# DLRM tower: the first batch tile's pair products start before the last picked table, with a new step order and new PSUM homes for that pick and for tile 0's layers 2 and 3

A Trainium2 kernel in raw Bass, reviewed for correctness before it was run.

## The reference

~~~python
import numpy as np
import jax
import jax.numpy as jnp
def _softmax(x, axis=-1):
    return jax.nn.softmax(x, axis=axis)
def _gelu(x):
    return jax.nn.gelu(x, approximate=True)
def _silu(x):
    return jax.nn.silu(x)
def _sigmoid(x):
    return jax.nn.sigmoid(x)
def _layernorm(x, axis=-1, eps=1e-05):
    m = jnp.mean(x, axis=axis, keepdims=True)
    v = jnp.var(x, axis=axis, keepdims=True)
    return (x - m) / jnp.sqrt(v + eps)
def _scatter_add(tgt, idx, src, axis=0):
    return tgt.at[idx].add(src)
def _segment_sum(src, seg, n):
    return jax.ops.segment_sum(src, seg, n)
kernel_name = 'mk_dlrm_tower_d1_rec_r8_4334e6'
def setup_inputs(seed: int=0):
    np.random.seed(seed)
    _w = jnp.asarray
    def _rec_inputs():
        import jax
        import jax.numpy as jnp
        _tk = jax.random.key(seed)
        dense_ctx = jax.random.normal(jax.random.fold_in(_tk, 190), (512, 16), jnp.float32)
        ids = jnp.stack([jax.random.randint(jax.random.fold_in(_tk, 200 + f), (512,), 0, v, jnp.int32) for f, v in enumerate([125000, 12500, 12500, 1250, 12500, 1000, 12500, 1250, 1250, 12500, 1000, 12500, 1000, 1250, 12500, 1250, 1250, 1250, 1250, 12500, 1250, 1250, 1250, 1000, 1000, 1000, 1250])], axis=1)
        tbl_0 = 0.05 * jax.random.normal(jax.random.fold_in(_tk, 500 + 0), (125000, 128), jnp.float32)
        tbl_1 = 0.05 * jax.random.normal(jax.random.fold_in(_tk, 500 + 1), (12500, 128), jnp.float32)
        tbl_2 = 0.05 * jax.random.normal(jax.random.fold_in(_tk, 500 + 2), (12500, 128), jnp.float32)
        tbl_3 = 0.05 * jax.random.normal(jax.random.fold_in(_tk, 500 + 3), (1250, 128), jnp.float32)
        tbl_4 = 0.05 * jax.random.normal(jax.random.fold_in(_tk, 500 + 4), (12500, 128), jnp.float32)
        tbl_5 = 0.05 * jax.random.normal(jax.random.fold_in(_tk, 500 + 5), (1000, 128), jnp.float32)
        tbl_6 = 0.05 * jax.random.normal(jax.random.fold_in(_tk, 500 + 6), (12500, 128), jnp.float32)
        tbl_7 = 0.05 * jax.random.normal(jax.random.fold_in(_tk, 500 + 7), (1250, 128), jnp.float32)
        tbl_8 = 0.05 * jax.random.normal(jax.random.fold_in(_tk, 500 + 8), (1250, 128), jnp.float32)
        tbl_9 = 0.05 * jax.random.normal(jax.random.fold_in(_tk, 500 + 9), (12500, 128), jnp.float32)
        tbl_10 = 0.05 * jax.random.normal(jax.random.fold_in(_tk, 500 + 10), (1000, 128), jnp.float32)
        tbl_11 = 0.05 * jax.random.normal(jax.random.fold_in(_tk, 500 + 11), (12500, 128), jnp.float32)
        tbl_12 = 0.05 * jax.random.normal(jax.random.fold_in(_tk, 500 + 12), (1000, 128), jnp.float32)
        tbl_13 = 0.05 * jax.random.normal(jax.random.fold_in(_tk, 500 + 13), (1250, 128), jnp.float32)
        tbl_14 = 0.05 * jax.random.normal(jax.random.fold_in(_tk, 500 + 14), (12500, 128), jnp.float32)
        tbl_15 = 0.05 * jax.random.normal(jax.random.fold_in(_tk, 500 + 15), (1250, 128), jnp.float32)
        tbl_16 = 0.05 * jax.random.normal(jax.random.fold_in(_tk, 500 + 16), (1250, 128), jnp.float32)
        tbl_17 = 0.05 * jax.random.normal(jax.random.fold_in(_tk, 500 + 17), (1250, 128), jnp.float32)
        tbl_18 = 0.05 * jax.random.normal(jax.random.fold_in(_tk, 500 + 18), (1250, 128), jnp.float32)
        tbl_19 = 0.05 * jax.random.normal(jax.random.fold_in(_tk, 500 + 19), (12500, 128), jnp.float32)
        tbl_20 = 0.05 * jax.random.normal(jax.random.fold_in(_tk, 500 + 20), (1250, 128), jnp.float32)
        tbl_21 = 0.05 * jax.random.normal(jax.random.fold_in(_tk, 500 + 21), (1250, 128), jnp.float32)
        tbl_22 = 0.05 * jax.random.normal(jax.random.fold_in(_tk, 500 + 22), (1250, 128), jnp.float32)
        tbl_23 = 0.05 * jax.random.normal(jax.random.fold_in(_tk, 500 + 23), (1000, 128), jnp.float32)
        tbl_24 = 0.05 * jax.random.normal(jax.random.fold_in(_tk, 500 + 24), (1000, 128), jnp.float32)
        tbl_25 = 0.05 * jax.random.normal(jax.random.fold_in(_tk, 500 + 25), (1000, 128), jnp.float32)
        tbl_26 = 0.05 * jax.random.normal(jax.random.fold_in(_tk, 500 + 26), (1250, 128), jnp.float32)
        _rk = jax.random.fold_in(_tk, 7)
        W_top1 = 0.0521996 * jax.random.normal(jax.random.fold_in(_tk, 801), (367, 512), jnp.float32)
        W_top2 = 0.0441942 * jax.random.normal(jax.random.fold_in(_tk, 802), (512, 256), jnp.float32)
        W_top3 = 0.0625 * jax.random.normal(jax.random.fold_in(_tk, 803), (256, 1), jnp.float32)
        b_top1 = jnp.zeros((512,), jnp.float32)
        b_top2 = jnp.zeros((256,), jnp.float32)
        return (dense_ctx, ids, tbl_0, tbl_1, tbl_2, tbl_3, tbl_4, tbl_5, tbl_6, tbl_7, tbl_8, tbl_9, tbl_10, tbl_11, tbl_12, tbl_13, tbl_14, tbl_15, tbl_16, tbl_17, tbl_18, tbl_19, tbl_20, tbl_21, tbl_22, tbl_23, tbl_24, tbl_25, tbl_26, W_top1, b_top1, W_top2, b_top2, W_top3)
    dense_ctx, ids, tbl_0, tbl_1, tbl_2, tbl_3, tbl_4, tbl_5, tbl_6, tbl_7, tbl_8, tbl_9, tbl_10, tbl_11, tbl_12, tbl_13, tbl_14, tbl_15, tbl_16, tbl_17, tbl_18, tbl_19, tbl_20, tbl_21, tbl_22, tbl_23, tbl_24, tbl_25, tbl_26, W_top1, b_top1, W_top2, b_top2, W_top3 = _rec_inputs()
    def _L0_rec_setup():
        import jax, jax.numpy as jnp
        import numpy as np
        NUM_FEATURES = 27
        EMBED_DIM = 128
        BATCH = 4096
        key = jax.random.key(seed)
        inputs = jax.random.normal(key, (BATCH, NUM_FEATURES, EMBED_DIM), dtype=jnp.float32)
        return {'inputs': inputs}
    _L0_rec_all = _L0_rec_setup()
    _L0_rec_in = {k: v for k, v in _L0_rec_all.items() if k in ()}
    del _L0_rec_all
    return {'dense_ctx': dense_ctx, 'ids': ids, 'tbl_0': tbl_0, 'tbl_1': tbl_1, 'tbl_2': tbl_2, 'tbl_3': tbl_3, 'tbl_4': tbl_4, 'tbl_5': tbl_5, 'tbl_6': tbl_6, 'tbl_7': tbl_7, 'tbl_8': tbl_8, 'tbl_9': tbl_9, 'tbl_10': tbl_10, 'tbl_11': tbl_11, 'tbl_12': tbl_12, 'tbl_13': tbl_13, 'tbl_14': tbl_14, 'tbl_15': tbl_15, 'tbl_16': tbl_16, 'tbl_17': tbl_17, 'tbl_18': tbl_18, 'tbl_19': tbl_19, 'tbl_20': tbl_20, 'tbl_21': tbl_21, 'tbl_22': tbl_22, 'tbl_23': tbl_23, 'tbl_24': tbl_24, 'tbl_25': tbl_25, 'tbl_26': tbl_26, 'W_top1': W_top1, 'b_top1': b_top1, 'W_top2': W_top2, 'b_top2': b_top2, 'W_top3': W_top3}
def reference(dense_ctx, ids, tbl_0, tbl_1, tbl_2, tbl_3, tbl_4, tbl_5, tbl_6, tbl_7, tbl_8, tbl_9, tbl_10, tbl_11, tbl_12, tbl_13, tbl_14, tbl_15, tbl_16, tbl_17, tbl_18, tbl_19, tbl_20, tbl_21, tbl_22, tbl_23, tbl_24, tbl_25, tbl_26, W_top1, b_top1, W_top2, b_top2, W_top3):
    import jax
    import jax.numpy as jnp
    def _L0_rec_ref(inputs):
        import jax, jax.numpy as jnp
        import numpy as np
        NUM_FEATURES = 27
        EMBED_DIM = 128
        BATCH = 4096
        interactions = jnp.einsum('bnd,bmd->bnm', inputs, inputs)
        n = inputs.shape[1]
        i, j = jnp.triu_indices(n, k=1)
        return interactions[:, i, j]
    e = jnp.stack([tbl_0[ids[:, 0]], tbl_1[ids[:, 1]], tbl_2[ids[:, 2]], tbl_3[ids[:, 3]], tbl_4[ids[:, 4]], tbl_5[ids[:, 5]], tbl_6[ids[:, 6]], tbl_7[ids[:, 7]], tbl_8[ids[:, 8]], tbl_9[ids[:, 9]], tbl_10[ids[:, 10]], tbl_11[ids[:, 11]], tbl_12[ids[:, 12]], tbl_13[ids[:, 13]], tbl_14[ids[:, 14]], tbl_15[ids[:, 15]], tbl_16[ids[:, 16]], tbl_17[ids[:, 17]], tbl_18[ids[:, 18]], tbl_19[ids[:, 19]], tbl_20[ids[:, 20]], tbl_21[ids[:, 21]], tbl_22[ids[:, 22]], tbl_23[ids[:, 23]], tbl_24[ids[:, 24]], tbl_25[ids[:, 25]], tbl_26[ids[:, 26]]], axis=1)
    z = _L0_rec_ref(e)
    z = z.reshape(z.shape[0], -1)
    h = jnp.concatenate([z, dense_ctx], axis=1)
    h = jnp.maximum(h @ W_top1 + b_top1, 0.0)
    h = jnp.maximum(h @ W_top2 + b_top2, 0.0)
    y = h @ W_top3
    return y
_drawn_inputs = setup_inputs
def setup_inputs(seed=0):
    import zlib
    import numpy as np
    out = dict(_drawn_inputs(seed))
    spreads = {'b_top1': (0.0, 0.1), 'b_top2': (0.0, 0.1)}
    factors = {}
    for name, (base, spread) in spreads.items():
        noise = np.random.default_rng([zlib.crc32(name.encode()), seed]).standard_normal(out[name].shape)
        drawn = base * np.exp(spread * noise) if base else spread * noise
        out[name] = jnp.asarray(drawn.astype(out[name].dtype))
    for name, factor in factors.items():
        out[name] = (out[name] * factor).astype(out[name].dtype)
    return out
~~~

## The kernel before

This version passed the check below.

~~~python
import concourse.bass as bass
from concourse import mybir
from contextlib import ExitStack
def dlrm_tower(nc, dense_rows, ids, picked_ids, gathered_tables, picked_tables,
               w1_chunks, b1_cols, w2, b2_cols, w3_cols, out):
    fp32 = mybir.dt.float32
    fp32r = mybir.dt.float32r
    i32 = mybir.dt.int32
    ALU = mybir.AluOpType
    ACT = mybir.ActivationFunctionType
    P = 128
    FG = len(gathered_tables) - 1
    FP, B = picked_ids.shape
    F = FG + FP
    D = gathered_tables[0].shape[1]
    T = B // P
    S = 2
    G = P // S
    H = 4 // S
    R = P // H
    Q = S * H
    GH = G // H
    QUADS = [list(range(f, min(f + 4, FG))) for f in range(0, FG, 4)]
    NQ = len(QUADS)
    def quad(t, q):
        return QUADS[q] + [FG] if t == T - 1 and q == NQ - 1 else QUADS[q]
    def looked_up(k):
        return B - P if k == FP - 1 else B
    GB = 16 // S
    GU = 2 * GB
    U = GH // GU
    DN = dense_rows.shape[0]
    NC = len(CHUNKS)
    PAIR_ROWS = [sum(end - first for step, offset, first, end in chunk) for chunk in CHUNKS]
    DENSE_IN = 2
    DH = DN // DENSE_IN
    ROWS = [n + (DH if c < DENSE_IN else 0) for c, n in enumerate(PAIR_ROWS)]
    N1 = w2.shape[0] // P
    N2 = w2.shape[1] // P
    ORDER = [0, 2, 1, 3]
    V = P
    CH = [t.shape[0] // V for t in picked_tables]
    CM = max(CH)
    WARM_UP = 14
    BY_ACT = [2 if chunks == min(CH) else 3 for chunks in CH]
    HOT_SPLIT = 3
    TABLES = 3
    RING = 10
    DUE = [2, 3, 4, 5, 6, 7, 9, 10, 11]
    DURING_PICKS = len(DUE)
    BY_CHUNK = (0, T - 1)
    L1_SIGNALS = [0, N1, N1 + 2, N1 + 4]
    SP_READS = [(0, 1), (0, 1, 2), (0, 1, 2), (0,)]
    ACT_READS = [(2,), (), (), (1,)]
    POOL_READS = (2,)
    ctx = ExitStack()
    with ctx:
        def sb(name, shape, dt=fp32):
            return ctx.enter_context(nc.sbuf_tensor(name, shape, dt))
        def pb(name, shape, dt=fp32):
            return ctx.enter_context(nc.psum_tensor(name, shape, dt))
        def sem(name):
            return ctx.enter_context(nc.semaphore(name))
        ids_sb = sb("ids_sb", [P, T, FG + 1], i32)
        pick_ids = sb("pick_ids", [V, TABLES, B], i32)
        row_int = sb("row_int", [V, 2, CM], i32)
        row_no = sb("row_no", [V, 2, CM])
        table = sb("table", [V, TABLES, CM, D])
        parts = sb("parts", [V, 2, 2, CM, D], fp32r)
        hot = sb("hot", [V, 2, CM, B], fp32r)
        ident = sb("ident", [P, P])
        rows = sb("rows", [P, RING, 4, D])
        ET = sb("ET", [P, T, G, F, S])
        gram = sb("gram", [P, 2, S, F, GH])
        zT = sb("zT", [P, T, NC, P])
        w1_sb = sb("w1_sb", [P, NC, N1 * P])
        w2_sb = sb("w2_sb", [P, N1, N2 * P])
        w3_sb = sb("w3_sb", [P, N2])
        b1_sb = sb("b1_sb", [P, N1])
        b2_sb = sb("b2_sb", [P, N2])
        h1 = sb("h1", [P, N1, P])
        h2 = sb("h2", [P, N2, P])
        y_sb = table[0:1, 0, 0:B // D, :].rearrange("o a d -> o (a d)")
        psT = pb("psT", [P, 2, 4, P])
        psG = pb("psG", [P, 2, 2, 512])
        psH = pb("psH", [P, 2, 4, P])
        def h1_psum(t, n):
            return psG[:, n // 2, n % 2, 0:P] if t in BY_CHUNK else psH[:, n // 2, n % 2, :]
        def h2_psum(t, n):
            if t == 0:
                return psG[:, 0, 0, P * (n + 1):P * (n + 2)]
            return psH[:, n, 2, :] if t == T - 1 else psH[:, 0, 2 + n, :]
        def y_psum(t):
            if t == 0:
                return psG[0:1, 1, 0, P:2 * P]
            return psH[0:1, 0 if t == T - 1 else 1, 3, :]
        psP = psG[:, :, 0, :]
        psN = psH[:, 1, 0, 0:2 * CM].rearrange("p (x c) -> p x c", x=2)
        grams = nc.dram_tensor("pair_grams", (T, S, G, F * GH), fp32, kind="Internal").ap()
        ids_in = sem("ids_in")
        banks_zero = sem("banks_zero")
        ident_zero = sem("ident_zero")
        ident_ready = sem("ident_ready")
        w1_in = sem("w1_in")
        w2_in = sem("w2_in")
        small_in = sem("small_in")
        dense_in = sem("dense_in")
        gathered = [[sem(f"gathered_{t}_{q}") for q in range(NQ)] for t in range(T)]
        first_ids_in = sem("first_ids_in")
        pick_ids_in = [sem(f"pick_ids_in_{k}") for k in range(FP)]
        row_int_ready = sem("row_int_ready")
        row_no_ready = sem("row_no_ready")
        table_in = [sem(f"table_in_{k}") for k in range(FP)]
        distance_ready = sem("distance_ready")
        last_hot_ready = sem("last_hot_ready")
        half_hot_ready = sem("half_hot_ready")
        hot_ready = sem("hot_ready")
        high_ready = sem("high_ready")
        first_half_ready = sem("first_half_ready")
        low_ready = sem("low_ready")
        filled = sem("filled")
        picked = sem("picked")
        picked_out = sem("picked_out")
        et_dve = sem("et_dve")
        et_act = sem("et_act")
        multiplied = [sem(f"multiplied_{h}") for h in range(H)]
        gram_dve = sem("gram_dve")
        gram_act = sem("gram_act")
        gram_out = [sem(f"gram_out_{t}") for t in range(T)]
        chunk_in = [[sem(f"chunk_in_{t}_{c}") for c in range(NC)] for t in range(T)]
        l1_done = sem("l1_done")
        l2_done = sem("l2_done")
        l3_done = sem("l3_done")
        h1_dve = sem("h1_dve")
        h1_act = sem("h1_act")
        h2_dve = sem("h2_dve")
        h2_act = sem("h2_act")
        y_ready = sem("y_ready")
        out_done = sem("out_done")
        def write_gram(eng, t, s):
            eng.dma_start(grams[t, s, :, :], gram[s:P:S, t % 2, s, :, :].rearrange("q j g -> q (j g)")
                          ).then_inc(gram_out[t], 16)
        def wait_written(eng, t):
            eng.wait_ge(gram_out[t], 16 * S)
        def read_pairs(eng, t, c):
            r = 0
            for step, offset, first, end in CHUNKS[c]:
                n = end - first
                src = grams[t, :, :, :].rearrange("s (h i) x -> (s h) (i x)", h=H)
                src = src[:, 0:step * GH * end].rearrange("q (m k g) -> k m q g", k=step, g=GH)
                eng.dma_start(zT[r:r + n, t, c, :].rearrange("r (q g) -> r q g", q=Q),
                              src[offset, first:end, :, :]).then_inc(chunk_in[t][c], 16)
                r += n
        def row_number(k, c):
            return row_no[:, int(CH[k] != min(CH)), c:c + 1]
        BY_DVE = [n >= DURING_PICKS and n % 2 == 0 for n in range(T * NQ)]
        def wait_copied(eng, n):
            if sum(BY_DVE[:n]):
                eng.wait_ge(et_dve, sum(BY_DVE[:n]))
            if n - sum(BY_DVE[:n]):
                eng.wait_ge(et_act, n - sum(BY_DVE[:n]))
        def quad_views(n):
            fs = quad(*divmod(n, NQ))
            return (ET[:, n // NQ, :, fs[0]:fs[-1] + 1, :],
                    psT[:, n % 2, 0:len(fs), :].rearrange("d f (s g) -> d g f s", s=S))
        def unit_views(m, bank):
            t, u = divmod(m, U)
            g = GU * u + GB * bank
            return (gram[:, t % 2, :, :, g:g + GB].rearrange("p s j g -> p g j s"),
                    psG[:, m % 2, bank, 0:GB * S * F].rearrange("p (g j s) -> p g j s", j=F, s=S))
        def units(t):
            return [("unit", U * t + u) for u in range(U)]
        def quads(a, b):
            return [("quad", n) for n in range(a, b)]
        def mlp(t):
            return [("layer1", t), ("layer2", t), ("layer2_end", t)]
        steps = quads(9, 10) + units(0) + [("write", 0), ("unit", U)] + quads(10, 12) + [("unit", U + 1), ("read", 0), ("write", 1)]
        steps += units(2) + [("write", 2)] + quads(12, 13) + mlp(0) + quads(13, 14)
        steps += [("layer1", 1), ("layer3", 0), ("layer2", 1), ("layer2_end", 1)] + quads(14, 16) + [("layer3", 1)]
        steps += units(3) + [("write", 3)]
        steps += mlp(2) + [("read", T - 1), ("layer3", T - 2), ("chunk", 0), ("chunk", 1), ("chunk", 2),
                           ("relu1", T - 1), ("layer2", T - 1), ("layer3", T - 1)]
        block = ctx.enter_context(nc.Block())
        @block.sync
        def _(sp):
            sp.dma_start(ids_sb[:, :, :], ids).then_inc(ids_in, 16)
            for k in range(FP):
                if k >= TABLES:
                    sp.wait_ge(hot_ready, 2 * (k - TABLES + 1))
                    sp.wait_ge(last_hot_ready, k - TABLES + 1)
                if k == 0:
                    sp.dma_start(pick_ids[:, 0, B // 2:B], picked_ids[0, B // 2:B].partition_broadcast(V)).then_inc(pick_ids_in[0], 16)
                else:
                    sp.dma_start(pick_ids[:, k % TABLES, :], picked_ids[k].partition_broadcast(V)
                                 ).then_inc(pick_ids_in[k], 16)
                if k >= TABLES:
                    sp.wait_ge(low_ready, k - TABLES + 1)
                sp.dma_start(table[:, k % TABLES, 0:CH[k], :],
                             picked_tables[k].rearrange("(p c) d -> p c d", c=CH[k])).then_inc(table_in[k], 16)
                if k == TABLES - 1:
                    for c in range(DENSE_IN):
                        sp.dma_start(zT[PAIR_ROWS[c]:ROWS[c], :, c, :],
                                     dense_rows[DH * c:DH * (c + 1), :].rearrange("k (t p) -> k t p", p=P)).then_inc(dense_in, 16)
                    sp.dma_start(b1_sb[:, :], b1_cols).then_inc(small_in, 16)
                    sp.dma_start(b2_sb[:, :], b2_cols).then_inc(small_in, 16)
                    sp.dma_start(w3_sb[:, :], w3_cols).then_inc(small_in, 16)
            sp.wait_ge(hot_ready, 2 * FP)
            sp.dma_start(w1_sb[:, :, :], w1_chunks).then_inc(w1_in, 16)
            sp.dma_start(w2_sb[:, :, :], w2.rearrange("(k p) n -> p k n", p=P)).then_inc(w2_in, 16)
            for t in range(T):
                sp.wait_ge(gram_dve, U * (t + 1))
                sp.wait_ge(gram_act, U * (t + 1))
                write_gram(sp, t, 0)
                wait_written(sp, t)
                for c in SP_READS[t]:
                    read_pairs(sp, t, c)
            sp.wait_ge(y_ready, T)
            sp.dma_start(out.rearrange("b o -> o b"), y_sb[:, :]).then_inc(out_done, 16)
            sp.wait_ge(out_done, 16)
        @block.gpsimd
        def _(pool):
            pool.memset(ident[:, :], 0.0).then_inc(ident_zero, 1)
            pool.wait_ge(ident_zero, 1)
            pool.affine_select(out=ident[:, :], in_=ident[:, :], compare_op=ALU.not_equal, fill=1.0, base=0,
                               pattern=[[-1, P]], channel_multiplier=1).then_inc(ident_ready, 1)
            for x, chunks in enumerate((min(CH), max(CH))):
                pool.iota(row_int[:, x, :], pattern=[[1, CM]], base=0, channel_multiplier=chunks
                          ).then_inc(row_int_ready, 1)
            pool.wait_ge(row_int_ready, 2)
            pool.wait_ge(ids_in, 16)
            for n in range(T * NQ):
                t, q = divmod(n, NQ)
                if n >= RING:
                    pool.wait_ge(filled, n - RING + 1)
                for x, f in enumerate(quad(t, q)):
                    pool.indirect_dma_start(
                        out=rows[:, n % RING, x, :], out_offset=None, in_=gathered_tables[f],
                        in_offset=bass.IndirectOffsetOnAxis(ap=ids_sb[:, t, f:f + 1], axis=0),
                    ).then_inc(gathered[t][q], 16)
            wait_written(pool, T - 1)
            for c in POOL_READS:
                read_pairs(pool, T - 1, c)
        @block.tensor
        def _(pe):
            def transposes(n):
                t, q = divmod(n, NQ)
                pe.wait_ge(gathered[t][q], 16 * len(quad(t, q)))
                if n >= 2:
                    wait_copied(pe, n - 1)
                for x, f in enumerate(quad(t, q)):
                    last = pe.transpose(psT[:, n % 2, x, :], rows[:, n % RING, x, :], ident[:, :])
                last.then_inc(filled, 1)
            def pick(k):
                if k >= 2:
                    pe.wait_ge(picked_out, k - 1)
                for x, ready in enumerate((high_ready, low_ready)):
                    if k == 0 and x == 0:
                        pe.wait_ge(first_half_ready, 1)
                    else:
                        pe.wait_ge(ready, k + 1)
                    for c in range(CH[k]):
                        if k == 0 and x == 0 and c == CH[k] // 2:
                            pe.wait_ge(high_ready, 1)
                        if k == 0 and x == 0 and c == 0:
                            pe.wait_ge(half_hot_ready, 1)
                        if x == 0:
                            own = CH[k] - BY_ACT[k]
                            if c < own:
                                pe.wait_ge(hot_ready, 2 * k + (1 if c < HOT_SPLIT else 2))
                            else:
                                pe.wait_ge(last_hot_ready, k + 1)
                        last = pe.matmul(psP[:, k % 2, 0:looked_up(k)], parts[:, k % 2, x, c, :], hot[:, k % 2, c, 0:looked_up(k)],
                                         start=x == 0 and c == 0, stop=x == 1 and c == CH[k] - 1)
                last.then_inc(picked, 1)
            def product_unit(m):
                t, u = divmod(m, U)
                if u == 0:
                    wait_copied(pe, NQ * (t + 1))
                if m == 0:
                    pe.wait_ge(picked_out, FP)
                    pe.wait_ge(banks_zero, 1)
                for bank in range(2):
                    if m >= 2:
                        pe.wait_ge(gram_act if bank else gram_dve, m - 1)
                    for x in range(GB):
                        for h in range(H):
                            group = ET[:, t, GH * h + GU * u + GB * bank + x, :, :].rearrange("d f s -> d (f s)")
                            last = pe.matmul(psG[R * h:R * h + S * F, m % 2, bank, S * F * x:S * F * (x + 1)],
                                             group, group, start=True, stop=True)
                            if x == GB - 1:
                                last.then_inc(multiplied[h], 1)
            def layer1(t):
                for c in range(NC):
                    pe.wait_ge(chunk_in[t][c], 16 * len(CHUNKS[c]))
                if t > 1:
                    pe.wait_ge(y_ready, t)
                for n in range(N1):
                    for c in range(NC):
                        last = pe.matmul(h1_psum(t, n), w1_sb[0:ROWS[c], c, P * n:P * (n + 1)],
                                         zT[0:ROWS[c], t, c, :], start=c == 0, stop=c == NC - 1)
                    if n % 2 == 1:
                        last.then_inc(l1_done, 1)
            def layer1_chunk(t, c):
                products = U * (T if t == T - 1 else T - 1)
                if c == 0 and t == 0:
                    pe.wait_ge(w1_in, 16)
                    pe.wait_ge(dense_in, 16 * DENSE_IN)
                pe.wait_ge(chunk_in[t][c], 16 * len(CHUNKS[c]))
                for n in ORDER if c == NC - 1 else range(N1):
                    if c == 0:
                        pe.wait_ge(gram_act if n % 2 else gram_dve, products - 1 + n // 2)
                    last = pe.matmul(h1_psum(t, n), w1_sb[0:ROWS[c], c, P * n:P * (n + 1)],
                                     zT[0:ROWS[c], t, c, :], start=c == 0, stop=c == NC - 1)
                    if c == NC - 1:
                        last.then_inc(l1_done, 1)
            def layer2(t, outputs):
                if t == 0:
                    pe.wait_ge(w2_in, 16)
                if t not in BY_CHUNK:
                    pe.wait_ge(h1_dve, 2 * (t + 1))
                    order = [(k, n) for n in outputs for k in range(N1)]
                else:
                    order = [(k, n) for n in outputs for k in ORDER]
                first, end = order[0][0], order[-1][0]
                for k, n in order:
                    pe.wait_ge(h1_dve if k < 2 else h1_act, 2 * t + 1 + k % 2)
                    last = pe.matmul(h2_psum(t, n), w2_sb[:, k, P * n:P * (n + 1)], h1[:, k, :],
                                     start=k == first, stop=k == end)
                    if k == end:
                        last.then_inc(l2_done, 1)
            def layer3(t):
                if t == 0:
                    pe.wait_ge(small_in, 48)
                elif t < T - 1:
                    pe.wait_ge(y_ready, t)
                for k in range(N2):
                    if k == 1 and t == T - 1:
                        pe.wait_ge(h2_act, 1)
                    else:
                        pe.wait_ge(h2_dve, N2 * t + k + 1)
                    last = pe.matmul(y_psum(t), w3_sb[:, k:k + 1], h2[:, k, :], start=k == 0, stop=k == N2 - 1)
                last.then_inc(l3_done, 1)
            pe.wait_ge(ident_ready, 1)
            for x in range(WARM_UP):
                pe.matmul(psH[:, 0, 0, :], ident[:, :], ident[:, :], start=True, stop=True)
            for x in range(FP):
                pick(x)
                for n in range(DURING_PICKS):
                    if DUE[n] == x:
                        transposes(n)
            for step, x in steps:
                if step == "unit":
                    product_unit(x)
                elif step == "quad":
                    transposes(x)
                elif step == "layer1" and x in BY_CHUNK:
                    for c in range(NC):
                        layer1_chunk(x, c)
                elif step == "layer1":
                    layer1(x)
                elif step == "layer2":
                    layer2(x, range(1 if x < T - 1 else N2))
                elif step == "layer2_end":
                    layer2(x, range(1, N2))
                elif step == "layer3":
                    layer3(x)
                elif step == "chunk":
                    layer1_chunk(T - 1, x)
        @block.vector
        def _(dve):
            def quad_copy(n):
                if BY_DVE[n]:
                    dve.wait_ge(filled, n + 1)
                    dve.tensor_copy(*quad_views(n)).then_inc(et_dve, 1)
            def first_hot():
                shape = [V, HOT_SPLIT, B // 2]
                numbers = psN[:, 0, 0:HOT_SPLIT].unsqueeze(2).to_broadcast(shape)
                dve.wait_ge(first_ids_in, 16)
                dve.tensor_tensor(hot[:, 0, 0:HOT_SPLIT, 0:B // 2], pick_ids[:, 0, 0:B // 2].unsqueeze(1).to_broadcast(shape),
                                  numbers, ALU.is_equal).then_inc(half_hot_ready, 1)
                dve.wait_ge(pick_ids_in[0], 16)
                dve.tensor_tensor(hot[:, 0, 0:HOT_SPLIT, B // 2:B], pick_ids[:, 0, B // 2:B].unsqueeze(1).to_broadcast(shape),
                                  numbers, ALU.is_equal).then_inc(hot_ready, 1)
            def make_hot(k):
                dve.wait_ge(pick_ids_in[k], 16)
                if k >= 2:
                    dve.wait_ge(picked, k - 1)
                own = CH[k] - BY_ACT[k]
                for first, end in ((0, HOT_SPLIT), (HOT_SPLIT, own))[k == 0:]:
                    many = looked_up(k)
                    shape = [V, end - first, many]
                    numbers = psN[:, int(CH[k] != min(CH)), first:end]
                    dve.tensor_tensor(hot[:, k % 2, first:end, 0:many], pick_ids[:, k % TABLES, 0:many].unsqueeze(1).to_broadcast(shape),
                                      numbers.unsqueeze(2).to_broadcast(shape), ALU.is_equal).then_inc(hot_ready, 1)
            def split_low(k):
                dve.wait_ge(high_ready, k + 1)
                dve.tensor_tensor(parts[:, k % 2, 1, 0:CH[k], :], table[:, k % TABLES, 0:CH[k], :],
                                  parts[:, k % 2, 0, 0:CH[k], :], ALU.subtract).then_inc(low_ready, 1)
            def unit_copies(m):
                if m // U >= 2:
                    wait_written(dve, m // U - 2)
                for h in range(H):
                    dve.wait_ge(multiplied[h], 2 * m + 1)
                dve.tensor_copy(*unit_views(m, 0)).then_inc(gram_dve, 1)
            def relu1(t):
                for n in range(2):
                    dve.wait_ge(l1_done, L1_SIGNALS[t] + 1 + (2 * n if t in BY_CHUNK else 0))
                    dve.tensor_scalar(h1[:, n, :], h1_psum(t, n), b1_sb[:, n:n + 1], 0.0, ALU.add, ALU.max
                                      ).then_inc(h1_dve, 1)
            def relu2(t):
                if t < T - 1:
                    dve.wait_ge(l2_done, N2 * (t + 1))
                else:
                    dve.wait_ge(l2_done, N2 * t + 1)
                for n in range(N2 if t < T - 1 else 1):
                    dve.tensor_scalar(h2[:, n, :], h2_psum(t, n), b2_sb[:, n:n + 1], 0.0, ALU.add, ALU.max
                                      ).then_inc(h2_dve, 1)
            def take_y(t):
                dve.wait_ge(l3_done, t + 1)
                dve.tensor_copy(y_sb[:, P * t:P * (t + 1)], y_psum(t)).then_inc(y_ready, 1)
            dve.memset(psG[:, :, 1, :], 0.0).then_inc(banks_zero, 1)
            dve.wait_ge(row_no_ready, 2)
            first_hot()
            for k in range(FP):
                make_hot(k)
                split_low(k)
            dve.wait_ge(small_in, 48)
            for step, x in steps:
                if step == "unit":
                    unit_copies(x)
                elif step == "quad":
                    quad_copy(x)
                elif step in ("layer1", "relu1"):
                    relu1(x)
                elif step == "layer2_end" or step == "layer2" and x == T - 1:
                    relu2(x)
                elif step == "layer3":
                    take_y(x)
        @block.scalar
        def _(act):
            def quad_copy(n):
                if not BY_DVE[n]:
                    act.wait_ge(filled, n + 1)
                    act.copy(*quad_views(n)).then_inc(et_act, 1)
            def pick_copy(k):
                act.wait_ge(picked, k + 1)
                tiles = looked_up(k) // P
                act.copy(ET[:, 0:tiles, :, F - 1 - k, :], psP[:, k % 2, 0:P * tiles].rearrange("d (t s g) -> d t g s", t=tiles, s=S)
                         ).then_inc(picked_out, 1)
            def split_high(k):
                act.wait_ge(table_in[k], 16)
                if k >= 2:
                    act.wait_ge(picked, k - 1)
                half = CH[k] // 2
                if k == 0:
                    act.copy(parts[:, k % 2, 0, 0:half, :], table[:, k % TABLES, 0:half, :]).then_inc(first_half_ready, 1)
                    act.copy(parts[:, k % 2, 0, half:CH[k], :], table[:, k % TABLES, half:CH[k], :]).then_inc(high_ready, 1)
                else:
                    act.copy(parts[:, k % 2, 0, 0:CH[k], :], table[:, k % TABLES, 0:CH[k], :]).then_inc(high_ready, 1)
            def make_last_hot(k):
                if k == 0:
                    act.wait_ge(first_ids_in, 16)
                act.wait_ge(pick_ids_in[k], 16)
                chunks = range(CH[k] - BY_ACT[k], CH[k])
                for c in chunks:
                    act.activation(hot[:, k % 2, c, 0:looked_up(k)], pick_ids[:, k % TABLES, 0:looked_up(k)], ACT.Abs, bias=row_number(k, c),
                                   scale=-1.0).then_inc(distance_ready, 1)
                act.wait_ge(distance_ready, sum(BY_ACT[:k + 1]))
                last = hot[:, k % 2, chunks[0]:CH[k], 0:looked_up(k)]
                act.activation(last, last, ACT.Relu, bias=1.0, scale=-1.0).then_inc(last_hot_ready, 1)
            def unit_copies(m):
                if m // U >= 2:
                    wait_written(act, m // U - 2)
                for h in range(H):
                    act.wait_ge(multiplied[h], 2 * m + 2)
                act.copy(*unit_views(m, 1)).then_inc(gram_act, 1)
            def write_half(t):
                act.wait_ge(gram_dve, U * (t + 1))
                act.wait_ge(gram_act, U * (t + 1))
                write_gram(act, t, 1)
            def read_half(t):
                wait_written(act, t)
                for c in ACT_READS[t]:
                    read_pairs(act, t, c)
            def relu1(t):
                for n in range(2, 4):
                    act.wait_ge(l1_done, L1_SIGNALS[t] + 2 + (2 * (n - 2) if t in BY_CHUNK else 0))
                    act.activation(h1[:, n, :], h1_psum(t, n), ACT.Relu, bias=b1_sb[:, n:n + 1]).then_inc(h1_act, 1)
            def last_relu2():
                act.wait_ge(l2_done, N2 * T)
                act.activation(h2[:, 1, :], h2_psum(T - 1, 1), ACT.Relu, bias=b2_sb[:, 1:2]).then_inc(h2_act, 1)
            act.dma_start(pick_ids[:, 0, 0:B // 2], picked_ids[0, 0:B // 2].partition_broadcast(V)).then_inc(first_ids_in, 16)
            act.wait_ge(row_int_ready, 2)
            act.copy(row_no[:, :, :], row_int[:, :, :]).then_inc(row_no_ready, 1)
            act.copy(psN, row_int[:, :, :]).then_inc(row_no_ready, 1)
            act.wait_ge(row_no_ready, 2)
            split_high(0)
            make_last_hot(0)
            for x in range(FP):
                if x + 1 < FP:
                    split_high(x + 1)
                    make_last_hot(x + 1)
                pick_copy(x)
                for n in range(DURING_PICKS):
                    if DUE[n] == x:
                        quad_copy(n)
            act.wait_ge(small_in, 48)
            for step, x in steps:
                if step == "unit":
                    unit_copies(x)
                elif step == "quad":
                    quad_copy(x)
                elif step == "write":
                    write_half(x)
                elif step == "read":
                    read_half(x)
                elif step in ("layer1", "relu1"):
                    relu1(x)
                elif step == "layer2" and x == T - 1:
                    last_relu2()
def feature_order(sizes, picked):
    by_size = sorted(range(len(sizes)), key=lambda f: (-sizes[f], f))
    gather, pick = by_size[:-picked], by_size[-picked:]
    return gather, pick[::-1]
def chunk_rows(features, n_dense):
    n = len(features)
    def pair(i, j):
        a, b = sorted((features[i], features[j]))
        return a * n - a * (a + 1) // 2 + b - a - 1
    chunks = [[pair(*divmod(step * m + offset, n)) for step, offset, first, end in chunk for m in range(first, end)]
              for chunk in CHUNKS]
    for c in range(2):
        chunks[c] += [n * (n - 1) // 2 + x for x in range(n_dense // 2 * c, n_dense // 2 * (c + 1))]
    return [c + [-1] * (128 - len(c)) for c in chunks]
PICKED = 12
CHUNKS = [[(7, 1, 0, 104), (28, 7, 0, 13)], [(7, 2, 0, 104), (28, 7, 13, 26)], [(7, 3, 0, 104), (28, 14, 0, 13)]]
def kernel(**inputs):
    import numpy as np
    import concourse.bacc as bacc
    from concourse.bass_utils import run_bass_kernel_spmd
    def columns(v):
        return np.ascontiguousarray(np.asarray(v).reshape(-1, 128).T)
    ids = np.asarray(inputs["ids"])
    n_dense = inputs["dense_ctx"].shape[1]
    gather, pick = feature_order([inputs[f"tbl_{f}"].shape[0] for f in range(ids.shape[1])], PICKED)
    w1 = np.asarray(inputs["W_top1"])
    w1_chunks = np.zeros((128, len(CHUNKS), w1.shape[1]), w1.dtype)
    for c, chunk in enumerate(chunk_rows(gather + pick[::-1], n_dense)):
        for p, row in enumerate(chunk):
            if row >= 0:
                w1_chunks[p, c] = w1[row]
    gathered = gather + pick[-1:]
    arrays = {
        "in_dense": np.ascontiguousarray(np.asarray(inputs["dense_ctx"]).T),
        "in_ids": np.ascontiguousarray(ids[:, gathered].reshape(-1, 128, len(gathered)).transpose(1, 0, 2)),
        "in_picked_ids": np.ascontiguousarray(ids[:, pick].T),
        "in_w1": w1_chunks,
        "in_b1": columns(inputs["b_top1"]),
        "in_w2": np.ascontiguousarray(inputs["W_top2"]),
        "in_b2": columns(inputs["b_top2"]),
        "in_w3": columns(inputs["W_top3"]),
    }
    for f in gather + pick:
        table = np.asarray(inputs[f"tbl_{f}"])
        if f in pick:
            table = np.concatenate([table, np.zeros((-len(table) % 128, table.shape[1]), table.dtype)])
        arrays[f"in_tbl_{f}"] = np.ascontiguousarray(table)
    nc = bacc.Bacc("TRN2", target_bir_lowering=False, num_devices=1)
    aps = {name: nc.dram_tensor(name, a.shape, mybir.dt.from_np(a.dtype), kind="ExternalInput").ap()
           for name, a in arrays.items()}
    out = nc.dram_tensor("out_y", (ids.shape[0], 1), mybir.dt.float32, kind="ExternalOutput").ap()
    dlrm_tower(nc, aps["in_dense"], aps["in_ids"], aps["in_picked_ids"],
               [aps[f"in_tbl_{f}"] for f in gathered], [aps[f"in_tbl_{f}"] for f in pick],
               aps["in_w1"], aps["in_b1"], aps["in_w2"], aps["in_b2"], aps["in_w3"], out)
    r = run_bass_kernel_spmd(nc, [arrays], core_ids=[0])
    return r.results[0]["out_y"]
~~~

## The change

The last picked table now serves tiles 1 to 3, and tile 0's copy of that feature is gathered with its last quad. Tile 0's pair products can therefore start after eleven picks, and the last pick runs while tile 0's gram is being written out. That pick gets its own PSUM bank in `psH`, so it does not disturb the product banks in `psG`. Tile 0's layers 1 and 2 move ahead of tile 2's products, its layer 2 and 3 results use the same `psH` places as tiles 1 and 2, and the `w2` load is delayed behind the first gram reads.

~~~diff
--- before.py
+++ after.py
@@ -22,11 +22,13 @@
     GH = G // H
     QUADS = [list(range(f, min(f + 4, FG))) for f in range(0, FG, 4)]
     NQ = len(QUADS)
     def quad(t, q):
-        return QUADS[q] + [FG] if t == T - 1 and q == NQ - 1 else QUADS[q]
+        return QUADS[q] + [FG] if t == 0 and q == NQ - 1 else QUADS[q]
     def looked_up(k):
-        return B - P if k == FP - 1 else B
+        return slice(P if k == FP - 1 else 0, B)
+    def how_many(k):
+        return B - looked_up(k).start
     GB = 16 // S
     GU = 2 * GB
     U = GH // GU
     DN = dense_rows.shape[0]
@@ -45,9 +47,9 @@
     BY_ACT = [2 if chunks == min(CH) else 3 for chunks in CH]
     HOT_SPLIT = 3
     TABLES = 3
     RING = 10
-    DUE = [2, 3, 4, 5, 6, 7, 9, 10, 11]
+    DUE = [2, 3, 4, 5, 6, 7, 9, 10, 10]
     DURING_PICKS = len(DUE)
     BY_CHUNK = (0, T - 1)
     L1_SIGNALS = [0, N1, N1 + 2, N1 + 4]
     SP_READS = [(0, 1), (0, 1, 2), (0, 1, 2), (0,)]
@@ -86,16 +88,13 @@
         psH = pb("psH", [P, 2, 4, P])
         def h1_psum(t, n):
             return psG[:, n // 2, n % 2, 0:P] if t in BY_CHUNK else psH[:, n // 2, n % 2, :]
         def h2_psum(t, n):
-            if t == 0:
-                return psG[:, 0, 0, P * (n + 1):P * (n + 2)]
             return psH[:, n, 2, :] if t == T - 1 else psH[:, 0, 2 + n, :]
         def y_psum(t):
-            if t == 0:
-                return psG[0:1, 1, 0, P:2 * P]
             return psH[0:1, 0 if t == T - 1 else 1, 3, :]
-        psP = psG[:, :, 0, :]
+        def picked_psum(k):
+            return psH[:, 0, 0:T - 1, :].rearrange("p t s -> p (t s)") if k == FP - 1 else psG[:, k % 2, 0, :]
         psN = psH[:, 1, 0, 0:2 * CM].rearrange("p (x c) -> p x c", x=2)
         grams = nc.dram_tensor("pair_grams", (T, S, G, F * GH), fp32, kind="Internal").ap()
         ids_in = sem("ids_in")
         banks_zero = sem("banks_zero")
@@ -173,12 +172,12 @@
         def quads(a, b):
             return [("quad", n) for n in range(a, b)]
         def mlp(t):
             return [("layer1", t), ("layer2", t), ("layer2_end", t)]
-        steps = quads(9, 10) + units(0) + [("write", 0), ("unit", U)] + quads(10, 12) + [("unit", U + 1), ("read", 0), ("write", 1)]
-        steps += units(2) + [("write", 2)] + quads(12, 13) + mlp(0) + quads(13, 14)
-        steps += [("layer1", 1), ("layer3", 0), ("layer2", 1), ("layer2_end", 1)] + quads(14, 16) + [("layer3", 1)]
-        steps += units(3) + [("write", 3)]
+        steps = units(0) + [("write", 0), ("pick", FP - 1)] + quads(9, 10) + [("read", 0)] + units(1) + [("write", 1)]
+        steps += quads(10, 11) + [("layer1", 0)] + quads(11, 12) + [("layer2", 0), ("layer2_end", 0)] + units(2) + [("write", 2)]
+        steps += quads(12, 13) + [("layer3", 0), ("layer1", 1)] + quads(13, 14) + [("layer2", 1), ("layer2_end", 1)]
+        steps += quads(14, 16) + [("layer3", 1)] + units(3) + [("write", 3)]
         steps += mlp(2) + [("read", T - 1), ("layer3", T - 2), ("chunk", 0), ("chunk", 1), ("chunk", 2),
                            ("relu1", T - 1), ("layer2", T - 1), ("layer3", T - 1)]
         block = ctx.enter_context(nc.Block())
         @block.sync
@@ -203,18 +202,19 @@
                                      dense_rows[DH * c:DH * (c + 1), :].rearrange("k (t p) -> k t p", p=P)).then_inc(dense_in, 16)
                     sp.dma_start(b1_sb[:, :], b1_cols).then_inc(small_in, 16)
                     sp.dma_start(b2_sb[:, :], b2_cols).then_inc(small_in, 16)
                     sp.dma_start(w3_sb[:, :], w3_cols).then_inc(small_in, 16)
-            sp.wait_ge(hot_ready, 2 * FP)
+            sp.wait_ge(hot_ready, 2 * (FP - 1))
             sp.dma_start(w1_sb[:, :, :], w1_chunks).then_inc(w1_in, 16)
-            sp.dma_start(w2_sb[:, :, :], w2.rearrange("(k p) n -> p k n", p=P)).then_inc(w2_in, 16)
             for t in range(T):
                 sp.wait_ge(gram_dve, U * (t + 1))
                 sp.wait_ge(gram_act, U * (t + 1))
                 write_gram(sp, t, 0)
                 wait_written(sp, t)
                 for c in SP_READS[t]:
                     read_pairs(sp, t, c)
+                if t == 0:
+                    sp.dma_start(w2_sb[:, :, :], w2.rearrange("(k p) n -> p k n", p=P)).then_inc(w2_in, 16)
             sp.wait_ge(y_ready, T)
             sp.dma_start(out.rearrange("b o -> o b"), y_sb[:, :]).then_inc(out_done, 16)
             sp.wait_ge(out_done, 16)
         @block.gpsimd
@@ -268,18 +268,20 @@
                             if c < own:
                                 pe.wait_ge(hot_ready, 2 * k + (1 if c < HOT_SPLIT else 2))
                             else:
                                 pe.wait_ge(last_hot_ready, k + 1)
-                        last = pe.matmul(psP[:, k % 2, 0:looked_up(k)], parts[:, k % 2, x, c, :], hot[:, k % 2, c, 0:looked_up(k)],
+                        last = pe.matmul(picked_psum(k), parts[:, k % 2, x, c, :], hot[:, k % 2, c, looked_up(k)],
                                          start=x == 0 and c == 0, stop=x == 1 and c == CH[k] - 1)
                 last.then_inc(picked, 1)
             def product_unit(m):
                 t, u = divmod(m, U)
                 if u == 0:
                     wait_copied(pe, NQ * (t + 1))
                 if m == 0:
+                    pe.wait_ge(picked_out, FP - 1)
+                    pe.wait_ge(banks_zero, 1)
+                if m == U:
                     pe.wait_ge(picked_out, FP)
-                    pe.wait_ge(banks_zero, 1)
                 for bank in range(2):
                     if m >= 2:
                         pe.wait_ge(gram_act if bank else gram_dve, m - 1)
                     for x in range(GB):
@@ -300,9 +302,9 @@
                                          zT[0:ROWS[c], t, c, :], start=c == 0, stop=c == NC - 1)
                     if n % 2 == 1:
                         last.then_inc(l1_done, 1)
             def layer1_chunk(t, c):
-                products = U * (T if t == T - 1 else T - 1)
+                products = U * (T if t == T - 1 else 2)
                 if c == 0 and t == 0:
                     pe.wait_ge(w1_in, 16)
                     pe.wait_ge(dense_in, 16 * DENSE_IN)
                 pe.wait_ge(chunk_in[t][c], 16 * len(CHUNKS[c]))
@@ -342,15 +344,17 @@
                 last.then_inc(l3_done, 1)
             pe.wait_ge(ident_ready, 1)
             for x in range(WARM_UP):
                 pe.matmul(psH[:, 0, 0, :], ident[:, :], ident[:, :], start=True, stop=True)
-            for x in range(FP):
+            for x in range(FP - 1):
                 pick(x)
                 for n in range(DURING_PICKS):
                     if DUE[n] == x:
                         transposes(n)
             for step, x in steps:
-                if step == "unit":
+                if step == "pick":
+                    pick(x)
+                elif step == "unit":
                     product_unit(x)
                 elif step == "quad":
                     transposes(x)
                 elif step == "layer1" and x in BY_CHUNK:
@@ -386,12 +390,11 @@
                 if k >= 2:
                     dve.wait_ge(picked, k - 1)
                 own = CH[k] - BY_ACT[k]
                 for first, end in ((0, HOT_SPLIT), (HOT_SPLIT, own))[k == 0:]:
-                    many = looked_up(k)
-                    shape = [V, end - first, many]
+                    shape = [V, end - first, how_many(k)]
                     numbers = psN[:, int(CH[k] != min(CH)), first:end]
-                    dve.tensor_tensor(hot[:, k % 2, first:end, 0:many], pick_ids[:, k % TABLES, 0:many].unsqueeze(1).to_broadcast(shape),
+                    dve.tensor_tensor(hot[:, k % 2, first:end, looked_up(k)], pick_ids[:, k % TABLES, looked_up(k)].unsqueeze(1).to_broadcast(shape),
                                       numbers.unsqueeze(2).to_broadcast(shape), ALU.is_equal).then_inc(hot_ready, 1)
             def split_low(k):
                 dve.wait_ge(high_ready, k + 1)
                 dve.tensor_tensor(parts[:, k % 2, 1, 0:CH[k], :], table[:, k % TABLES, 0:CH[k], :],
@@ -443,10 +446,10 @@
                     act.wait_ge(filled, n + 1)
                     act.copy(*quad_views(n)).then_inc(et_act, 1)
             def pick_copy(k):
                 act.wait_ge(picked, k + 1)
-                tiles = looked_up(k) // P
-                act.copy(ET[:, 0:tiles, :, F - 1 - k, :], psP[:, k % 2, 0:P * tiles].rearrange("d (t s g) -> d t g s", t=tiles, s=S)
+                tiles = how_many(k) // P
+                act.copy(ET[:, T - tiles:T, :, F - 1 - k, :], picked_psum(k).rearrange("d (t s g) -> d t g s", t=tiles, s=S)
                          ).then_inc(picked_out, 1)
             def split_high(k):
                 act.wait_ge(table_in[k], 16)
                 if k >= 2:
@@ -462,12 +465,12 @@
                     act.wait_ge(first_ids_in, 16)
                 act.wait_ge(pick_ids_in[k], 16)
                 chunks = range(CH[k] - BY_ACT[k], CH[k])
                 for c in chunks:
-                    act.activation(hot[:, k % 2, c, 0:looked_up(k)], pick_ids[:, k % TABLES, 0:looked_up(k)], ACT.Abs, bias=row_number(k, c),
+                    act.activation(hot[:, k % 2, c, looked_up(k)], pick_ids[:, k % TABLES, looked_up(k)], ACT.Abs, bias=row_number(k, c),
                                    scale=-1.0).then_inc(distance_ready, 1)
                 act.wait_ge(distance_ready, sum(BY_ACT[:k + 1]))
-                last = hot[:, k % 2, chunks[0]:CH[k], 0:looked_up(k)]
+                last = hot[:, k % 2, chunks[0]:CH[k], looked_up(k)]
                 act.activation(last, last, ACT.Relu, bias=1.0, scale=-1.0).then_inc(last_hot_ready, 1)
             def unit_copies(m):
                 if m // U >= 2:
                     wait_written(act, m // U - 2)
@@ -495,19 +498,20 @@
             act.copy(psN, row_int[:, :, :]).then_inc(row_no_ready, 1)
             act.wait_ge(row_no_ready, 2)
             split_high(0)
             make_last_hot(0)
-            for x in range(FP):
-                if x + 1 < FP:
-                    split_high(x + 1)
-                    make_last_hot(x + 1)
+            for x in range(FP - 1):
+                split_high(x + 1)
+                make_last_hot(x + 1)
                 pick_copy(x)
                 for n in range(DURING_PICKS):
                     if DUE[n] == x:
                         quad_copy(n)
             act.wait_ge(small_in, 48)
             for step, x in steps:
-                if step == "unit":
+                if step == "pick":
+                    pick_copy(x)
+                elif step == "unit":
                     unit_copies(x)
                 elif step == "quad":
                     quad_copy(x)
                 elif step == "write":
~~~

## The check

The check is the build for the chip, then a run in the instruction-level simulator with its race detector on. The run must end, and the outputs must be finite and agree with the reference within bounds. The ways it can end:

A. it passes
B. a data race: two accesses to the same memory (SBUF, PSUM or DRAM) that nothing orders, a PSUM bank conflict among them
C. a semaphore race: a wait that different increments can meet, or an increment or clear that is not ordered with a wait and can change what the wait sees
D. deadlock or hang: instructions wait on each other for ever, whether the build finds the cycle, the simulator stops, or the run times out
E. NaN or inf turns up in an output or on the way
F. wrong values: finite, but they differ from the reference by more than the check allows
G. a read of memory that was never written or still holds another tile's data, or an access out of bounds
H. the build refuses the kernel: no space, an operand or instruction that the hardware rules do not allow, or a check of the builder such as low-precision accumulation
I. the chip stops the program with an error

## The review, before the run

Sizes: FG=15, FP=12, T=4, U=2, NQ=4, CH is 8 or 10. `psG` is four banks, `psT` two and `psH` two.

**Last pick.**
- `looked_up(11)` is `slice(128, 512)` and `how_many` is 384. `ET[:, T - tiles:T, ...]` is tiles 1..3.
- Tile 0's feature 15 comes from quad 3, `[12, 13, 14, 15]`. The Pool loop, the `gathered` wait and `quad_views` all call `quad`, so the counts agree.
- `picked_psum(11)` is 384 contiguous columns of bank `psH[0]`. Before it, only the PE's own warm-up wrote there.
- DVE reads `psN` in the other bank, `psH[1]`.
- Unit 0 waits `picked_out` 11, which frees the `psG` pick banks. Unit 2 (`m == U`) waits 12, which covers ET tiles 1..3 and releases `psH[0]` before layer2(0).

**Progress.**
- ACT runs `split_high(11)` and `make_last_hot(11)` at x=10, before its steps. DVE finishes `make_hot(11)` and `split_low(11)` before its own.
- Pick 11 needs nothing that comes after it. Units 0 and 1 wait on no gram copy.
- Quads stay in order 0..15, and `DUE` has quad 8 at pick 10 on both PE and ACT.
- Unit 4 needs `et_dve` 1 and `et_act` 11. Quad 14 needs `et_dve` 2. All are met earlier in program order.
- SP's `w2` load follows tile 0's reads, and layer2(0) waits `w2_in`. No cycle found.

**Product banks.**
- `products` is 4 for tile 0, so layer1 waits for counts 3, 3, 4, 4. These are the copies of units 2 and 3 from exactly the four banks it overwrites.
- Unit 4 overwrites the h1 sums. Layer2(0) stands before it and waits `h1_dve` 2 and `h1_act` 2. Safe.
- The unused partitions of each product bank hold finite data from picks, the memset or tile 0's layer 1, and no pair read touches them.

**SBUF reuse.** `y_sb` lies in table slot 0, last used by k=9. DVE's `split_low(9)` waits on ACT's read of that slot and precedes any `take_y`. Gram buffers are still guarded by `wait_written`.

**`psH` with tile 0 moved in: least trust.**
- `h2_psum(0, n)` is `psH[:, 0, 2 + n, :]`. DVE's relu2(0) reads it, and layer3(0) waits `h2_dve` 1 and 2 before layer1(1) writes bank `psH[0]`. Safe.
- `y_psum(0)` is now `psH[0:1, 1, 3, :]`, in bank `psH[1]`. DVE reads it in `take_y(0)` after `l3_done` 1.
- The next PE steps are `("layer3", 0), ("layer1", 1)`. For n=2 and 3, layer1(1) writes `psH[:, 1, 0, :]` and `psH[:, 1, 1, :]`: the same bank, all partitions, partition 0 included.
- The only guard in `layer1` is `if t > 1: pe.wait_ge(y_ready, t)`, which skips t=1. That was right while tile 0's y lived in `psG[0:1, 1, 0, ...]`.
- No other wait closes the gap. `chunk_in[1]` depends on gram counts of 4 and on DMAs, all independent of `take_y(0)`. The next DVE-to-PE signal is `h1_dve` in layer2(1), after those writes. The `y_ready` 1 wait stands in layer3(1), later still.
- The columns differ (384..511 against 0..255), so no value is overwritten. The Trainium skill's "PSUM — Partial Sum Buffer" page counts a PE write beside a VectorE read in one bank and quadrant as a collision, even at disjoint columns.
- In time, six matmuls for n=0 and 1 come first, so `take_y(0)` probably finishes early. Nothing enforces that, and a detector that goes by ordering should report the pair.
- Every other `psH` hand-over carries such a wait, including the one for tile 2. The needed condition is `t > 0`.

**Numerics.** The pick arithmetic and the feature-to-weight-row mapping are unchanged. There are no uninitialised operands.

Chances: A 19%, B 72%, C 2%, D 2%, E 1%, F 2%, G 1%, H 1%, I 0%.

Forecast: B

## The result

The version failed with a data race.

~~~text
PsumBankConflict: PSUM bank conflict (core 0): DVE READ(psH) and the earlier PE WRITE(psH) both use PSUM bank 7, partitions 0-31, and nothing orders them: the earlier instruction is PE instruction #503 and engine DVE is only synchronized with PE instructions through #494. Two engines may not access one 2048-byte PSUM bank within the same 32-partition quadrant at the same time, reads included and whether or not their bytes overlap (here partitions 0-127 on PE and 0-0 on DVE): the bank is one single-ported RAM per partition and the hardware does not arbitrate. On trn2 the NEFF runs to completion and NRT reports TRAINIUM_NC_ERROR_TYPE_PSUM_COLLISION (NRT_EXEC_COMPLETED_WITH_ERR, code 1004), a colliding read can return corrupted data and a colliding Activation or DVE write is mostly dropped; measured for every pairing of a PE write, an Activation read or write and a DVE read or write in one block, clean across quadrants and across banks. Order the two with a semaphore wait, or put them on different banks. (neuron-cc's scheduler fences such pairs, in a pass concourse does not run; Tile serializes the accesses to each PSUM bank.)
Prior Instruction I-1066 :  PE Matmult out=[dt.float32@psH_set+512:[[1024, 128], [1, 128]]] in=[dt.float32@zT_set+640:[[1536, 117], [1, 128]], dt.float32@w1_sb_set+1280:[[1536, 117], [1, 128]]] start_tensor_calc=False stop_tensor_calc=True tile_size=(128, 128) tile_position=(0, 0) 
Current Instruction I-1371 : DVE TensorCopy wait:S[l3_done]>=1 out=[dt.float32@table_set:[[3840, 1], [1, 128]]] in=[dt.float32@psH_set+896:[[1024, 1], [1, 128]]]  update:S[y_ready]++1
~~~

## The repair

A later version passed the same check. Against the failing version:

~~~diff
--- before.py
+++ after.py
@@ -174,8 +174,8 @@
         def mlp(t):
             return [("layer1", t), ("layer2", t), ("layer2_end", t)]
         steps = units(0) + [("write", 0), ("pick", FP - 1)] + quads(9, 10) + [("read", 0)] + units(1) + [("write", 1)]
-        steps += quads(10, 11) + [("layer1", 0)] + quads(11, 12) + [("layer2", 0), ("layer2_end", 0)] + units(2) + [("write", 2)]
-        steps += quads(12, 13) + [("layer3", 0), ("layer1", 1)] + quads(13, 14) + [("layer2", 1), ("layer2_end", 1)]
+        steps += quads(10, 11) + [("layer1", 0)] + quads(11, 12) + [("layer2", 0), ("layer2_end", 0), ("unit", 2 * U), ("layer3", 0), ("unit", 2 * U + 1), ("write", 2)]
+        steps += quads(12, 13) + [("layer1", 1)] + quads(13, 14) + [("layer2", 1), ("layer2_end", 1)]
         steps += quads(14, 16) + [("layer3", 1)] + units(3) + [("write", 3)]
         steps += mlp(2) + [("read", T - 1), ("layer3", T - 2), ("chunk", 0), ("chunk", 1), ("chunk", 2),
                            ("relu1", T - 1), ("layer2", T - 1), ("layer3", T - 1)]
@@ -294,7 +294,7 @@
             def layer1(t):
                 for c in range(NC):
                     pe.wait_ge(chunk_in[t][c], 16 * len(CHUNKS[c]))
-                if t > 1:
+                if t > 0:
                     pe.wait_ge(y_ready, t)
                 for n in range(N1):
                     for c in range(NC):
~~~

## Which parts matter

Each of these was run through the same check:

- only the part of the repair at lines 177 to 178 (from `steps += quads(10, 11) + [("layer1", 0)] + quads(11, 12) + [("layer2",`) of the failing version: failed with a data race ("PsumBankConflict: PSUM bank conflict (core 0): PE WRITE(psH) and the earlier DVE READ(psH) both use PSUM bank 7, partitions 0-31, and nothing orders them: the earlier instruction is DVE instruction #49 and engine PE is only synchronized with DVE instructions through #47. Two engines may not access one 2048-byte PSUM bank within the same 32-partition quadrant at the same time, reads included and whether or not their bytes overlap (here partitions 0-0 on DVE and 0-127 on PE): the bank is one single-ported RAM per partition and the hardware does not arbitra")
- only the part of the repair at lines 297 to 297 (from `if t > 1:`) of the failing version: passed the check

## Why

**The lines.** The change deletes the `if t == 0:` branch of `y_psum`, so tile 0's layer 3 result goes to `psH[0:1, 1, 3, :]` as tile 1's does. `layer1` still guards its reuse of `psH` with `if t > 1:` before `pe.wait_ge(y_ready, t)`. Tile 1's layer 1 therefore writes `psH[:, 1, 0, :]` and `psH[:, 1, 1, :]` with no wait for DVE's read of tile 0's y. Before the change that y lay in `psG`, so skipping t=1 was harmless there.

**The bank.** `psT` takes two banks, `psG` four and `psH` two, so `psH[:, 1, ...]` is bank 7. The read offset 896 is 512 + 3·128, which is `y_psum(0)`.

**The write.** Its output offset 512 is `psH[:, 1, 0, :]`. Its `zT` offset 640 is 384 + 256, so t=1 and c=2. Its `w1_sb` offset 1280 is 1024 + 256, so c=2 and n=2.

**The numbers.** Only `pe.matmul` and `pe.transpose` are counted here:
- 14 warm-ups, 196 for picks 0 to 10 (6·16 + 5·20) and 35 transposes for quads 0 to 8 give 245.
- Units 0 and 1 add 64, pick 11 adds 20, quad 9 adds 4, units 2 and 3 add 64 and quad 10 adds 4, giving 401.
- `layer1` of tile 0 adds 12, quad 11 adds 3, layer 2 adds 8, units 4 and 5 add 64 and quad 12 adds 4, giving 492.
- `layer3(0)` is #493 and #494. `layer1(1)` starts at #495, and n=2, c=2 is #503.

DVE's `dve.wait_ge(l3_done, t + 1)` covers exactly up to #494. Nothing makes #503 wait for the copy, and nothing makes the copy wait for #503.

**The repair.** `if t > 0:` makes `layer1(1)` wait for `y_ready` 1, which the reading copy itself raises. Run alone, this line passed the check. It is a cure: the read is complete before PE's next write to the bank.

The moved steps, run alone, failed on the same bank with the roles exchanged. Counting DVE compute instructions, 38 come before the steps. Units 0 to 3 and quad 10 make 43, `relu1(0)` 45, `relu2(0)` 47, unit 4's copy 48 and `take_y(0)` #49. `layer3(0)` waits `h2_dve` 2, which is #47. The later waits of unit 5 and quad 12 ask for older copies, so PE has not learned of #49 when `layer1(1)` writes the bank. Moving the step puts work between the two accesses but adds no order.

**Not settled.** No run shows why the steps were moved as well. Starting the y copy earlier would shorten the new wait, but no timing is shown. The runs also do not show why the tool names #503 and not #501 or #502, which write the same bank.

## On a chip

It could do harm on a chip: by the Trainium skill's page "PSUM — Partial Sum Buffer", a TensorE write beside a VectorE read in one bank and quadrant ends the run with status 1004 and can return wrong data to the reader, even at disjoint columns. Here the reader takes tile 0's y, which goes straight to the output. That needs the two accesses to overlap in time, and no run on a chip is shown.

## The review in hindsight

The review was right in letter and place. The deciding step was to look up the new home of `y_psum(0)`, find the next PE writer of that bank in the step list (`("layer3", 0), ("layer1", 1)`), and test its guard with t=1: "The only guard in `layer1` is `if t > 1: pe.wait_ge(y_ready, t)`, which skips t=1." It then ruled out the other waits that might have ordered the pair, and named the condition `t > 0`, which alone passes.

One remark was weak: "six matmuls for n=0 and 1 come first, so `take_y(0)` probably finishes early." The tool names the PE write as the earlier instruction, so in the simulated run PE was already at n=2 when the read came. DVE's program order puts unit 5's copy and `quad_copy(12)` in front of `take_y(0)`, and these were left out of that estimate. The forecast did not rest on it, since the review went on to say that nothing enforces the order.

## What to carry to other kernels

When a change moves a PSUM result to another bank, list the next writer of the new bank and test its guard with the actual tile index. A condition such as `if t > 1` may encode where an earlier tile's data used to live. Check by bank and quadrant, since disjoint columns still conflict between engines. Work placed between two accesses does not by itself order them: the moved steps alone still failed, while one semaphore wait on the reader passed.
